# A change to a kernel

A Trainium2 kernel in raw Bass. Each change is traced through the code before it is run; then its result is given, and at the end why.

## The inputs

From the reference program:

~~~python
kernel_name = 'mk_decoder_postln_d2_seqx_r4_c6d460'
~~~

The reference program's inputs, by name, type and shape:

~~~text
x: float32 [4, 512, 512]
ctx_1024: float32 [4, 512, 256]
L0_attn_q_w: float32 [512, 512]
L0_attn_q_b: float32 [512]
L0_attn_k_w: float32 [512, 512]
L0_attn_k_b: float32 [512]
L0_attn_v_w: float32 [512, 512]
L0_attn_v_b: float32 [512]
L0_attn_o_w: float32 [512, 512]
L0_attn_o_b: float32 [512]
L0_xattn_in_proj_w: float32 [512, 256]
L0_xattn_conv_w: float32 [512, 1, 4]
L0_xattn_conv_b: float32 [512]
L0_xattn_x_proj_w: float32 [48, 512]
L0_xattn_dt_proj_w: float32 [512, 16]
L0_xattn_dt_proj_b: float32 [512]
L0_xattn_A_log: float32 [512, 16]
L0_xattn_D: float32 [512]
L0_ffn_w_fc: float32 [1280, 512]
L0_ffn_w_proj: float32 [512, 1280]
L1_attn_weight_qkv: float32 [768, 512]
L1_attn_weight_proj: float32 [512, 512]
L1_xattn_Wq: float32 [512, 2048]
L1_xattn_Wk: float32 [256, 2048]
L1_xattn_Wv: float32 [256, 2048]
L1_xattn_Wo: float32 [2048, 512]
L1_xattn_gq: float32 [128]
L1_xattn_gk: float32 [128]
L1_ffn_lut: float32 [16]
L1_ffn_gate_idx: int32 [1376, 512]
L1_ffn_up_idx: int32 [1376, 512]
L1_ffn_down_idx: int32 [512, 1376]
~~~

## The kernel

This version passes the check below. Parts that the changes do not touch are left out, as marked.

~~~python
from contextlib import ExitStack
import numpy as np
import concourse.bass as bass
from concourse import mybir
F32 = mybir.dt.float32
F32R = mybir.dt.float32r
I32 = mybir.dt.int32
U32 = mybir.dt.uint32
ALU = mybir.AluOpType
ACT = mybir.ActivationFunctionType
AX = mybir.AxisListType
P = 128
B, S, D = 4, 512, 512
KD = D // P
NT = S // P
# ... lines 16 to 26 left out
XH, XD = 16, 128
# ... lines 28 to 43 left out
START = 1
STORED0 = 16
def after(c, per, k):
    return c * per + k
# ... lines 48 to 59 left out
def build(nc, io, stages=5):
# ... lines 61 to 66 left out
    with ExitStack() as ctx:
# ... lines 68 to 205 left out
        def hold(eng):
            eng.sem_inc(passed, 1)
        def ln_first(dve, T, k, free, psum, x, scalar=None):
# ... lines 209 to 211 left out
            else:
                dve.scalar_tensor_tensor(rsum[:, k, :], psum, scalar, x, ALU.mult, ALU.add)\
# ... lines 214 to 217 left out
            hold(dve)
            dve.bn_aggr(mv[:, k, :], st6[:, k, 0:6]).then_inc(ln_moments, 1)
        def ln_pool(pool, T, k):
            pool.wait_ge(ln_moments, START + T + 1)
            hold(pool)
# ... lines 223 to 225 left out
        def ln_last(dve, T, k, dst):
            dve.wait_ge(ln_rstd, START + T + 1)
            dve.tensor_scalar(dst, rsum[:, k, :], mv[:, k, 0:1], rstd[:, k, 0:1],
                              ALU.subtract, ALU.mult).then_inc(ln_out, 1)
# ... lines 230 to 322 left out
        p4 = s4("p4", [P, NT, S])
        w_hi3 = Space(nc, s4.at)("w_hi3", [P, 2, D], F32R); w_lo3 = Space(nc, s4.at + 2 * 4 * D)("w_lo3", [P, 2, D], F32R)
        pT = s4("pT", [P, NT, S])
        sm4 = s4("sm4", [P, 16])
# ... lines 327 to 351 left out
        rs_ready = sem("rs_ready"); p_ready = sem("p_ready")
# ... lines 353 to 381 left out
        def _(sp):
# ... lines 383 to 415 left out
            for c in range(B):
# ... lines 417 to 424 left out
                hold(sp)
# ... lines 426 to 571 left out
        def _(pe):
# ... lines 573 to 828 left out
            if stages >= 4:
# ... lines 830 to 912 left out
                def turn_weights(c, hh):
                    pe.wait_ge(p_ready, START + after(c, 4 * XH, 4 * hh + 4))
                    for k in range(NT):
                        d = bank4(c, "pT", hh, k)
                        for t in range(NT):
                            m = pe.transpose(d[:, t * P:(t + 1) * P], p4[:, t, k * P:(k + 1) * P], ident[:, :])
# ... lines 919 to 1038 left out
        def _(act):
# ... lines 1040 to 1259 left out
            if stages >= 4:
                act.wait_ge(stage_loaded[3], START + L0[3])
                for c in range(B):
                    for p in (c % 2,):
# ... lines 1264 to 1286 left out
                        def exps(hh):
                            for t in range(NT):
                                act.wait_ge(nmax_ready, START + after(c, 4 * XH, 4 * hh + t + 1))
                                act.activation(p4[:, t, :], bank[4 + t][:, :], ACT.Exp, bias=sm4[:, 4 + t:5 + t],
                                               scale=rq[:, hh % 2, 1, t:t + 1], accum_out=sm4[:, 8 + t:9 + t]).then_inc(p_exp, 1)
# ... lines 1292 to 1369 left out
            if stages >= 5:
# ... lines 1371 to 1373 left out
                act.wait_ge(p_ready, START + B * 4 * XH)
# ... lines 1375 to 1418 left out
        def _(dve):
# ... lines 1420 to 1436 left out
            dve.tensor_scalar(A[:, :, :], A[:, :, :], -1.0, None, ALU.mult).then_inc(A_neg, 1)
            dve.tensor_scalar(qbn[:, :], qb[:, :], -1.0, None, ALU.mult).then_inc(A_neg, 1)
# ... lines 1439 to 1441 left out
            def conv(c, et):
                d, free = full("in", c, et)
                dve.wait_ge(du_ready, START + after(c, KI, 0))
                dve.tensor_scalar(u[:, et, :], d[:, :], cw[:, et, KW - 1:KW], None, ALU.mult).then_inc(conv_step, 1)
                for j in range(KW - 2, -1, -1):
                    late = KW - 1 - j
                    dve.wait_ge(conv_step, START + after(c, 3 * KI, 3 * et + late))
                    dve.scalar_tensor_tensor(u[:, et, late:], d[:, 0:S - late], cw[:, et, j:j + 1], u[:, et, late:],
                                             ALU.mult, ALU.add).then_inc(conv_step if j else free, 1)
# ... lines 1451 to 1471 left out
            def unit(c, U):
# ... lines 1473 to 1476 left out
                for n in range(2):
                    dve.wait_ge(dA_ready, START + 2 * G + n + 1)
                    dve.tensor_tensor_scan(h[:, s, n, :], bank[2 + n][:, :], h[:, s, n, :], 0.0,
                                           ALU.mult, ALU.add).then_inc(scanned, 1)
# ... lines 1481 to 1483 left out
                dve.tensor_tensor(h[:, s, :, :], h[:, s, :, :], Cb[:, w % 2, :, :], ALU.mult).then_inc(hC_ready, 1)
            def key_value(c, g):
                d, free = full("kv", c, g // 3)
                a = g % 3 * (P + 2)
                dve.tensor_tensor(kvb[:, g, :], d[:, a:a + P], blockmask[:, :], ALU.mult).then_inc(kv_masked, 1)
                m = dve.tensor_tensor(ksb[:, g, :], hmask[:, g, :], d[:, a + P:a + P + 1].to_broadcast([P, H0]), ALU.mult)
# ... lines 1490 to 1497 left out
            def attended(c, g):
                d, free = full("at", c, g)
                dve.wait_ge(*FREED["spread", c, g])
                dve.tensor_tensor(er[:, g // 2, g % 2, :], d[:, :], er[:, g // 2, g % 2, :], ALU.mult).then_inc(free, 1)
# ... lines 1502 to 1507 left out
            def gated(c):
                for et in range(KI):
                    dve.wait_ge(y_added, START + after(c, NU, NU - KI + et + 1))
                    dve.wait_ge(silu_ready, START + after(c, 2, et // 2 + 1))
                    dve.tensor_tensor(yacc[:, et, :], bank[4 + et][:, :], yacc[:, et, :], ALU.mult).then_inc(y_gated, 1)
# ... lines 1513 to 1523 left out
            dve.tensor_scalar(parts[:, 0:1], parts[:, 0:1], -1.0, None, ALU.mult).then_inc(parts_set, 1)
            for j in range(3):
                dve.tensor_scalar(pick[:, j, :], ones[0:6, :], parts[:, 1 + j:2 + j], None, ALU.mult)
            for et in range(KI):
                dve.tensor_scalar(diagD[:, et, :], ident[:, :], Dc[:, et:et + 1], None, ALU.mult).then_inc(D_ready, 1)
            dve.wait_ge(parts_set, START + 3)
            dve.wait_ge(rows_hi, START + 1)
            dve.scalar_tensor_tensor(rows[:, :], rows[:, :], parts[:, 0:1], rows_in[0:6, :], ALU.mult, ALU.add).then_inc(rows_ready, 1)
# ... lines 1532 to 1593 left out
            if stages >= 2:
# ... lines 1595 to 1599 left out
                dve.tensor_scalar(am[:, 1, 0:2], bank[6][:, 0:2], 1.0 / (D * F0), 1e-5, ALU.mult, ALU.max).then_inc(thr_set, 1)
                dve.wait_ge(thr_set, START + 1)
                dve.tensor_scalar(am[:, 1, 2:4], am[:, 1, 0:2], 0.7, None, ALU.mult).then_inc(thr_set, 1)
                dve.wait_ge(thr_set, START + 2)
                dve.tensor_scalar(am[:, 0, 2:4], am[:, 1, 2:4], -1.0, None, ALU.mult).then_inc(thr_set, 1)
# ... lines 1605 to 1615 left out
                for c in range(B):
                    for p in (c % 2,):
# ... lines 1618 to 1620 left out
                        for f in range(KF0):
                            dve.wait_ge(a_done, START + A0[1] + after(c, PER_A[1], 4 + f + 1))
                            dve.wait_ge(h_ready, START + after(c, KF0, max(0, f - 1)))
                            dve.tensor_tensor(h2[:, f % 2, :], hr[:, f % 2, :], hr[:, f % 2, :], ALU.mult).then_inc(h2_ready, 1)
# ... lines 1625 to 1632 left out
            if stages >= 3:
                dve.wait_ge(stage_loaded[2], START + L0[2])
                for c in range(B):
                    for p in (c % 2,):
# ... lines 1637 to 1653 left out
                        def attend(c, b):
# ... lines 1655 to 1660 left out
                            dve.tensor_tensor(s, s, r.rearrange("p (n a) -> p n a", a=1).to_broadcast([P, H0, b + 1]),
                                              ALU.mult).then_inc(p3_ready, 1)
# ... lines 1663 to 1666 left out
                            dve.tensor_tensor(dst, weight(b, 0), part(c, 0, (QPK + 1) * HD, 1).to_broadcast([P, KVH, QPK, HD]), ALU.mult)\
# ... lines 1668 to 1708 left out
            if stages >= 4:
                dve.wait_ge(stage_loaded[3], START + L0[3])
                dve.tensor_tensor(g2[:, 2:3], g2[:, 0:1], g2[:, 1:2], ALU.mult).then_inc(g2_ready, 1)
# ... lines 1712 to 1728 left out
                def choose(s, m, other, n, done):
                    dve.wait_ge(lut_step, START + 19 * n + done)
                    hold(dve)
# ... lines 1732 to 1763 left out
                        dve.wait_ge(w_rounded, START + KD + k + 1)
                        dve.tensor_tensor(wu_lo[:, k, :], wu[:, k, :], wu_hi[:, k, :], ALU.subtract).then_inc(up_split, 1)
                def y_rest(c):
                    for k in range(KD):
                        dve.wait_ge(a_done, START + A0[4] + after(c, PER_A[4], k + 1))
                        dve.tensor_tensor(y_lo[:, k, :], bank[k][:, :], y_hi[:, k, :], ALU.subtract).then_inc(y_split, 1)
                for c in range(B):
                    for p in (c % 2,):
                        def key_norms(c, g, tiles):
                            for t in tiles:
                                n = 4 * g + t
                                dve.wait_ge(a_done, evicted4(c, "k", g, t))
                                dve.wait_ge(k_sum, START + after(c, 16, max(0, n - 1)))
                                dve.wait_ge(ln_out, START + T0[3] + after(c if g else max(0, c - 1), 4, 0))
                                dve.tensor_tensor(rsum[:, t % 2, :], kt4[:, t, :], kt4[:, t, :], ALU.mult).then_inc(k_square, 1)
                                dve.wait_ge(k_square, START + after(c, 16, n + 1))
                                dve.tensor_reduce(kss[:, t, :], rsum[:, t % 2, :].rearrange("p (n d) -> p n d", d=XD), AX.X, ALU.add)\
                                    .then_inc(k_sum, 1)
                                dve.wait_ge(k_sum, START + after(c, 16, n + 1))
                                dve.tensor_scalar(kss[:, t, :], kss[:, t, :], 1.0 / XD, LN_EPS, ALU.mult, ALU.add).then_inc(k_mean, 1)
                        def key_scale(c, g):
                            for t in range(NT):
                                dve.wait_ge(k_pow, START + after(c, 16, 4 * g + t + 1))
                                v = kt4[:, t, :].rearrange("p (n d) -> p n d", d=XD)
                                dve.tensor_tensor(v, v, kss[:, t, :].rearrange("p (n a) -> p n a", a=1).to_broadcast([P, 4, XD]),
                                                  ALU.mult).then_inc(k_scaled, 1)
                        def query_mean(c, hh):
                            dve.wait_ge(rq_full, START + after(c, XH, hh + 1))
                            dve.wait_ge(p_exp, START + after(c, 4 * XH, max(0, 4 * hh - 4)))
                            dve.tensor_scalar(rq[:, hh % 2, 0, :], bank[3][:, 0:4], 1.0 / XD, LN_EPS, ALU.mult, ALU.add).then_inc(rq_raw, 1)
                        def q_rest(c, hh):
                            dve.wait_ge(a_done, evicted4(c, "q", hh))
                            dve.tensor_tensor(q_lo[:, :], bank[TILES4[c, "q", hh] % 3][:, :], q_hi[:, :], ALU.subtract).then_inc(q_split, 1)
                        def k_rest(c, hh):
                            dve.wait_ge(k_rounded, START + after(c, XH, hh + 1))
                            dve.tensor_tensor(k_lo[:, :], kr[:, :], k_hi[:, :], ALU.subtract).then_inc(k_split, 1)
                        def wxq_rest(n):
                            dve.wait_ge(wxq_rounded, START + n + 1)
                            dve.tensor_tensor(wxq_lo[:, n % 2, :, :], wxq[:, n % 2, :, :], wxq_hi[:, n % 2, :, :], ALU.subtract).then_inc(wxq_split, 1)
                        def wxk_rest(n):
                            dve.wait_ge(wxk_rounded, START + n + 1)
                            dve.tensor_tensor(wxk_lo, wxk[:, :, :], wxk_hi, ALU.subtract).then_inc(wxk_split, 1)
                        def wxv_rest(n):
                            dve.wait_ge(wxv_rounded, START + n + 1)
                            dve.tensor_tensor(wxv_lo, wxv[:, :, :], wxv_hi, ALU.subtract).then_inc(wxv_split, 1)
                        def ctx_rest(n):
                            dve.wait_ge(ctx_rounded, START + n + 1)
                            dve.tensor_tensor(ctx_lo[:, :, :], ctx4[:, :, :], ctx_hi[:, :, :], ALU.subtract).then_inc(ctx_split, 1)
                        def x3_rest(c, ks):
                            for k in ks:
                                dve.wait_ge(a_done, evicted4(c, "x", k))
                                dve.tensor_tensor(x_lo3[:, k, :], bank[TILES4[c, "x", k] % 3][:, :], x_hi3[:, k, :], ALU.subtract).then_inc(x3_split, 1)
                        def out_rest(hh):
                            dve.wait_ge(o_rounded, START + after(c, XH, hh + 1))
                            dve.tensor_tensor(o_lo3[:, hh % 2, :], oT[:, hh, :], o_hi3[:, hh % 2, :], ALU.subtract)
                            dve.tensor_tensor(w_lo3[:, hh % 2, :], woh[:, hh % 2, :], w_hi3[:, hh % 2, :], ALU.subtract).then_inc(o_split, 1)
                        if c == 0:
                            ctx_rest(0)
                            wxk_rest(0)
                            wxv_rest(0)
                            wxq_rest(0)
                            wxq_rest(1)
                            key_norms(0, 0, range(NT))
                            x3_rest(0, range(KD))
                            key_scale(0, 0)
                            q_rest(0, 0)
                            k_rest(0, 0)
                            query_mean(0, 0)
                        for hh in range(XH):
                            for t in range(NT):
                                n = 4 * hh + t
                                dve.wait_ge(v_full, START + V0[3] + after(c, PER_V[3], n + 1))
                                dve.tensor_reduce(sm4[:, t:t + 1], bank[4 + t][:, :], AX.X, ALU.max).then_inc(max_ready, 1)
                                if t == 0:
                                    dve.wait_ge(rq_pow, START + after(c, XH, hh + 1))
                                dve.wait_ge(max_ready, START + after(c, 4 * XH, n + 1))
                                dve.scalar_tensor_tensor(sm4[:, 4 + t:5 + t], sm4[:, t:t + 1], -1.0, rq[:, hh % 2, 1, t:t + 1],
                                                         ALU.mult, ALU.mult).then_inc(nmax_ready, 1)
                            if hh % 4 == 3 and hh < XH - 1:
                                key_scale(c, hh // 4 + 1)
# ... lines 1844 to 1852 stand in the diff
                            if hh % 4 == 0:
                                masks(n)
                            if hh % 4 == 2 and two:
                                second_pair(n + 1)
                            if hh + 1 < XH:
                                k_rest(c, hh + 1)
                                query_mean(c, hh + 1)
                            if hh % 4 == 0:
                                first_pair(n)
                                second_pair(n)
                            if hh % 4 == 1:
                                third_pair(n)
                                fourth_pair(n)
                            if hh % 4 == 1 and two:
                                masks(n + 1)
                                first_pair(n + 1)
                            if hh % 4 == 2 and two:
                                third_pair(n + 1)
                            if hh % 4 == 3 and two:
                                fourth_pair(n + 1)
                            if c == 0 and hh % 4 == 0 and hh // 4 + 1 < GROUPS:
                                wxv_rest(hh // 4 + 1)
                            if c == 0 and hh % 4 == 1 and hh // 4 + 1 < GROUPS:
                                wxk_rest(hh // 4 + 1)
                            if c == 0 and hh + 2 < XH:
                                wxq_rest(hh + 2)
                            if hh % 4 == 2 and hh // 4 < 3:
                                key_norms(c, hh // 4 + 1, range(NT))
                            if hh == 12 and c + 1 < B:
                                ctx_rest(c + 1)
                        if c < B - 1:
                            n = FIRST[c] + sum(LUTS[c])
                            for hh in range(XH):
                                out_rest(hh)
                                if hh == 1:
                                    x3_rest(c + 1, (0, 1))
                                if hh == 2:
                                    x3_rest(c + 1, (2, 3))
                                if 3 <= hh < 7:
                                    key_norms(c + 1, 0, (hh - 3,))
                                if hh == 7:
                                    masks(n)
                                if hh == 8:
                                    key_scale(c + 1, 0)
                                if hh == 9:
                                    first_pair(n)
                                if hh == 10:
                                    second_pair(n)
                                if hh == 11:
                                    q_rest(c + 1, 0)
                                if hh == 12:
                                    third_pair(n)
                                if hh == 13:
                                    k_rest(c + 1, 0)
                                    query_mean(c + 1, 0)
                                if hh == 14:
                                    fourth_pair(n)
                        if c == B - 1 and stages >= 5:
                            split_weights()
                            dve.wait_ge(v_full, START + V0[4])
                            y_rest(0)
                        dve.wait_ge(stored, STORED0 + 48 * B + 16 * c)
                        norms(3, c, lambda t: bank[4 + t][:, :], lambda t: xc[:, p, t, :], lambda t: xo[:, t, :], 0, 4 * XH)
            if stages >= 5:
                for c in range(B):
                    for p in (c % 2,):
                        for f, f0, fw in tiles(F1):
                            dve.wait_ge(a_done, START + A0[4] + after(c, PER_A[4], 4 + f + 1))
                            dve.wait_ge(v_full, START + V0[4] + after(c, PER_V[4], f + 1))
                            dve.tensor_tensor(h5[0:fw, f % 2, :], bank[2 + f % 2][0:fw, :], sg[0:fw, f % 2, :], ALU.mult).then_inc(h5_ready, 1)
                            if c == 0:
                                dve.wait_ge(down_rounded, START + f + 1)
                                dve.tensor_tensor(wdn_lo[0:fw, f, :], wdn[0:fw, f, :], wdn_hi[0:fw, f, :], ALU.subtract)\
                                    .then_inc(down_split, 1)
                            dve.wait_ge(h5_rounded, START + after(c, KF1, f + 1))
                            dve.tensor_tensor(h5_lo[0:fw, f % HR5, :], h5[0:fw, f % 2, :], h5_hi[0:fw, f % HR5, :], ALU.subtract)\
                                .then_inc(h5_split, 1)
                        if c + 1 < B:
                            y_rest(c + 1)
                        dve.wait_ge(stored, STORED0 + 64 * B + 16 * c)
                        norms(4, c, lambda t: bank[4 + t][:, :], lambda t: xc[:, p, t, :], lambda t: xo[:, t, :], 0, KF1)
        @block.gpsimd
        def _(pool):
# ... lines 1936 to 1944 left out
            def inputs(c, et):
                pool.wait_ge(dt_ready, START + after(c, 2, et // 2 + 1))
                pool.wait_ge(u_ready, START + after(c, KI, KI))
                if c:
                    pool.wait_ge(dBu_ready, START + c * NU - KI + et + 1)
                pool.tensor_tensor(du[:, et, :], dt[:, c % 2, et, :], u[:, et, :], ALU.mult).then_inc(du_ready, 1)
            def input_of(c, U):
                w, et = unit_of(U)
                G, W = c * NU + U, c * NW + w
                if et == 0:
                    pool.wait_ge(b_loaded[w % 2], START + 16 * (W // 2 + 1))
                if w == 0:
                    pool.wait_ge(du_ready, START + after(c, KI, et + 1))
                pool.wait_ge(y_added, START + max(0, G - HR + 1))
                pool.wait_ge(hC_ready, START + max(0, G - 2))
                pool.tensor_tensor(h[:, G % HR, :, :], du[:, et:et + 1, :].to_broadcast([P, 2, S]),
                                   Bb[:, w % 2, :, :], ALU.mult).then_inc(dBu_ready, 1)
            for et in range(KI):
                inputs(0, et)
            for c in range(B):
                for U in range(NU):
                    if U in (29, 30, 31):
                        ln_pool(pool, after(c, 8, U - 29), (U - 29) % 2)
                    if U == 0 and c:
                        ln_pool(pool, after(c - 1, 8, 3), 1)
                    if U in (4, 6) and c:
                        ln_pool(pool, after(c - 1, 8, U), 0)
                        ln_pool(pool, after(c - 1, 8, U + 1), 1)
                    if U == 8 and c:
                        store_chunk(0, c - 1)
                    input_of(c, U)
                if c + 1 < B:
                    for et in range(KI):
                        inputs(c + 1, et)
            for t in range(3, 8):
                ln_pool(pool, after(B - 1, 8, t), t % 2)
            store_chunk(0, B - 1)
            def scores_of(c, b):
                for a in range(b + 1):
                    m = pairs_to(b) + a
                    if a == 0:
                        pool.wait_ge(a_done, START + A0[2] + TILES3["qkv", c, b, 1] + 1)
                    pool.wait_ge(sc_ready, START + after(c, PAIRS, max(0, m - 1)))
                    pool.tensor_tensor(prod[:, m % 2, :, :, :], part(c, b, 0, QPK),
                                       part(c, a, QPK * HD, 1).to_broadcast([P, KVH, QPK, HD]), ALU.mult).then_inc(pr_ready, 1)
            def values_of(c, b):
                for a in range(1, b + 1):
                    m = adds_to(b) + a - 1
                    pool.wait_ge(p3_ready, START + after(c, B, b + 1))
                    pool.wait_ge(at_added, START + after(c, ADDS, max(0, m - 1)))
                    pool.tensor_tensor(pv[:, m % 2, :, :, :], weight(b, a),
                                       part(c, a, (QPK + 1) * HD, 1).to_broadcast([P, KVH, QPK, HD]), ALU.mult).then_inc(pv_ready, 1)
            def attention(c):
                if c == 0:
                    scores_of(0, 0)
                    scores_of(0, 1)
                    scores_of(0, 2)
                    values_of(0, 1)
                values_of(c, 2)
                scores_of(c, 3)
                ln_pool(pool, T0[2] + after(c, PER_T[2], 0), 0)
                values_of(c, 3)
                if c + 1 < B:
                    scores_of(c + 1, 0)
                ln_pool(pool, T0[2] + after(c, PER_T[2], 1), 1)
                if c + 1 < B:
                    scores_of(c + 1, 1)
                ln_pool(pool, T0[2] + after(c, PER_T[2], 2), 0)
                if c + 1 < B:
                    values_of(c + 1, 1)
                    scores_of(c + 1, 2)
                ln_pool(pool, T0[2] + after(c, PER_T[2], 3), 1)
                store_chunk(2, c)
            def key_rms(c, g):
                for t in range(NT):
                    pool.wait_ge(k_mean, START + after(c, 16, 4 * g + t + 1))
                    pool.tensor_tensor(kss[:, t, :], kss[:, t, :], mhalf[:, 0:4], ALU.pow).then_inc(k_pow, 1)
            def query_rms(c, hh):
                r = rq[:, hh % 2]
                pool.wait_ge(rq_raw, START + after(c, XH, hh + 1))
                pool.tensor_tensor(r[:, 0, :], r[:, 0, :], mhalf[:, 0:4], ALU.pow).then_inc(rq_one, 1)
# ... lines 2026 to 2031 stand in the diff
                    query_rms(0, 0)
                for hh in range(XH):
                    if hh:
# ... lines 2035 to 2040 stand in the diff
                for t in range(NT):
                    ln_pool(pool, T0[3] + after(c, PER_T[3], t), t % 2)
                store_chunk(3, c)
            for n in range(1, min(stages, 5)):
                if n == 2:
                    for c in range(B):
                        attention(c)
                    continue
                if n == 3:
                    for c in range(B):
                        cross(c)
                    continue
                with pool.Fori(0, B // 2) as i:
                    for p in range(2):
                        c = 2 * i + p
                        for t in range(NT):
                            ln_pool(pool, T0[n] + after(c, PER_T[n], t), t % 2)
                        store_chunk(n, c)
def kernel(**inp):
    import concourse.bacc as bacc
    from concourse.bass_utils import run_bass_kernel_spmd
    def arr(name, *shape):
        a = np.asarray(inp[name])
        return a.reshape(shape) if shape else a
    turned = {"wq": "L0_attn_q_w", "wk": "L0_attn_k_w", "wv": "L0_attn_v_w", "wo": "L0_attn_o_w",
              "w_in": "L0_xattn_in_proj_w", "w_xp": "L0_xattn_x_proj_w", "w_dt": "L0_xattn_dt_proj_w",
              "w_fc": "L0_ffn_w_fc", "w_proj": "L0_ffn_w_proj", "wqkv": "L1_attn_weight_qkv", "wpr": "L1_attn_weight_proj"}
    plain = {"x": "x", "q_b": "L0_attn_q_b", "k_b": "L0_attn_k_b", "v_b": "L0_attn_v_b", "o_b": "L0_attn_o_b",
             "conv_b": "L0_xattn_conv_b", "dt_b": "L0_xattn_dt_proj_b", "D": "L0_xattn_D", "A_log": "L0_xattn_A_log",
             "Wq": "L1_xattn_Wq", "Wk": "L1_xattn_Wk", "Wv": "L1_xattn_Wv", "Wo": "L1_xattn_Wo",
             "gq": "L1_xattn_gq", "gk": "L1_xattn_gk", "lut": "L1_ffn_lut"}
    host = {k: arr(v).T for k, v in turned.items()} | {k: arr(v) for k, v in plain.items()}
    for k in ("q_b", "conv_b", "dt_b", "D"):
        host[k] = host[k].reshape(KD, P).T
    for k in ("gq", "gk"):
        host[k] = host[k].reshape(P, 1)
    host["ctxT"] = arr("ctx_1024").transpose(0, 2, 1)
    host["conv_w"] = arr("L0_xattn_conv_w", DI, KW)
    host["idx"] = np.concatenate([arr(f"L1_ffn_{n}_idx").T.reshape(-1) for n in ("gate", "up", "down")]).reshape(UNITS, P, UL)
    head = np.arange(P) // HD
    host["c_ident"] = np.eye(P, dtype=np.float32)
    host["c_block"] = (head[:, None] == head[None, :]).astype(np.float32)
    host["c_hmask"] = (4 * np.arange(4)[None, :, None] + head[:, None, None] == np.arange(H0)[None, None, :]).astype(np.float32)
    host["c_hexp"] = (np.arange(H0)[:, None] == np.arange(D)[None, :] // HD).astype(np.float32)
    nc = bacc.Bacc("TRN2", target_bir_lowering=False, num_devices=1)
    host = {k: np.ascontiguousarray(v) for k, v in host.items()}
    io = {k: nc.dram_tensor(f"in_{k}", v.shape, mybir.dt.from_np(v.dtype), kind="ExternalInput").ap() for k, v in host.items()}
    io["out"] = nc.dram_tensor("out_x", [B, S, D], F32, kind="ExternalOutput").ap()
    build(nc, io)
    r = run_bass_kernel_spmd(nc, [{f"in_{k}": v for k, v in host.items()}], core_ids=[0])
    return r.results[0]["out_x"]
~~~

## The check

Each version is built for the chip and then run in the instruction-level simulator with its race detector on. The run must end, and the outputs must be finite and agree with the reference within bounds. A version can fail by a data race, a semaphore race, a deadlock, NaN or inf, wrong values, a read of memory that it has not written, or a refusal by the build. The simulator fills memory that was never written with NaN and refuses most reads of bytes that still belong to an earlier tile.

## Change 1, to the kernel above

~~~diff
--- before.py
+++ after.py
@@ -1844,9 +1844,8 @@
                             for t in range(NT):
                                 n = 4 * hh + t
                                 dve.wait_ge(p_exp, START + after(c, 4 * XH, n + 1))
+                                dve.wait_ge(p_ready, START + after(c, 4 * XH, max(0, n - 3)))
                                 dve.reciprocal(sm4[:, 12 + t:13 + t], sm4[:, 8 + t:9 + t]).then_inc(rs_ready, 1)
-                                dve.wait_ge(rs_ready, START + after(c, 4 * XH, n + 1))
-                                dve.tensor_scalar(p4[:, t, :], p4[:, t, :], sm4[:, 12 + t:13 + t], None, ALU.mult).then_inc(p_ready, 1)
                             g, n, two = hh // 4, FIRST[c] + sum(LUTS[c][:hh // 4]), LUTS[c][hh // 4] == 2
                             if hh + 1 < XH:
                                 q_rest(c, hh + 1)
@@ -2026,6 +2025,11 @@
                 pool.wait_ge(rq_one, START + after(c, XH, hh + 1))
                 hold(pool)
                 pool.tensor_scalar(r[:, 1, :], r[:, 0, :], float(XD) ** -0.5, None, ALU.mult).then_inc(rq_pow, 1)
+            def scale_weights(c, hh):
+                for t in range(NT):
+                    pool.wait_ge(rs_ready, START + after(c, 4 * XH, 4 * hh + t + 1))
+                    hold(pool)
+                    pool.tensor_scalar(p4[:, t, :], p4[:, t, :], sm4[:, 12 + t:13 + t], None, ALU.mult).then_inc(p_ready, 1)
             def cross(c):
                 if c == 0:
                     key_rms(0, 0)
@@ -2035,6 +2039,7 @@
                         query_rms(c, hh)
                     if hh % 4 == 3 and hh < XH - 1:
                         key_rms(c, hh // 4 + 1)
+                    scale_weights(c, hh)
                 if c + 1 < B:
                     key_rms(c + 1, 0)
                     query_rms(c + 1, 0)
~~~

### Trace

1. The diff, hunk by hunk.
 - Vector loop, per `hh`, `t`: adds `dve.wait_ge(p_ready, START + after(c, 4 * XH, max(0, n - 3)))` before the reciprocal into `sm4[:, 12 + t]`; removes the `rs_ready` wait and the scaling of `p4[:, t, :]` that incremented `p_ready`.
 - Pool: adds `scale_weights(c, hh)`: waits `rs_ready`, `hold(pool)`, scales `p4[:, t, :]` by `sm4[:, 12 + t]`, increments `p_ready`.
 - `cross`: calls `scale_weights(c, hh)` at the end of each `hh` trip.

2. Operand legality. `p4` and `sm4` come from `s4`, shapes [P, NT, S] and [P, 16]; the kernel has Vector write both and PE read `p4` as a transpose input, so they are SBUF. The Trainium skill's GPSIMD page bars PSUM only. The pool engine already runs `tensor_scalar(r[:, 1, :], r[:, 0, :], float(XD) ** -0.5, None, ALU.mult)`, with an immediate. A [P,1] pointer scalar is the new form here; `ln_pool`'s body is omitted. In-place output equals its input exactly, element by element.

3. Counts on `p_ready`. Before: one increment per (c, hh, t), 64 per c. After: likewise, from pool only. `turn_weights` waits START + 64c + 4hh + 4; the last, hh = 15, c = 3, is START + 256, equal to `act.wait_ge(p_ready, START + B * 4 * XH)`. The count agrees, and the incrementing engine is uniform.

4. Vector's new wait. For c = 0, n = 0..3 it asks START + 0, free. For n = 4 (hh = 1, t = 0) it asks START + 1: pool has scaled (0, t = 0), the prior reader of `sm4[:, 12]`. For n = 7, START + 4, the reader of column 15. For n = 63, START + 60, scale number 59, t = 3. At c = 1, n = 0 it asks START + 64: all of c = 0. At n = 1, again START + 64. So the WAR on each reciprocal column is covered.

5. Does Act overwrite `p4[:, t, :]` early? `exps(hh)` waits `nmax_ready` at 4hh + t + 1 in its printed lines; the waits before it lie in omitted lines. The old reader of `p4` is PE's transpose, which follows `p_ready`; the score tiles land in `bank[4 + t]`, and `d = bank4(c, "pT", hh, k)` is in PSUM. Before the change, Act's exp for hh + 1 needed PE to have transposed p4 of hh. With `nmax_ready` for hh + 1 now set by Vector without having scaled hh, is that still ordered? Vector's max for hh + 1 waits `v_full`, which PE raises after score matmuls. If PE issues scores of hh + 1 before `turn_weights(hh)`, `nmax_ready` gives no order, in either version; the old scaling gave no transpose order either. The order against PE must come from a wait outside the changed text or PE order, and any wait on the transposes implies the scaling too, since PE waits on `p_ready`. All transposes of hh come after the fourth scaling, so this closes transitively.

6. `sm4[:, 8 + t]`: Act's exp for hh + 1 writes the sum that the reciprocal reads. Formerly `p_ready` followed reciprocal completion; now pool's scaling waits `rs_ready`, so `p_ready` still implies it.

7. Removed waits: Vector's own `rs_ready` wait. Later Vector work depending on it? The next reciprocal rewrites column 12 + t at n + 4, after `p_ready` n + 1, which implies `rs_ready` n + 1. `p_exp` is still waited by Vector, so `query_mean` keeps its order.

8. Pool order and deadlock. Trip hh: `query_rms(hh)` if hh, then `key_rms(hh // 4 + 1)` when hh % 4 == 3, then scale. Vector trip hh: max/nmax needing `rq_pow` hh + 1 (pool's `query_rms(hh)`), then `key_scale(hh // 4 + 1)` at hh % 4 == 3 needing `k_pow`, then reciprocals. For hh = 3: pool query_rms(3) is fed by `query_mean(3)` in Vector trip 2; `key_rms(1)` by `key_norms(1)`, end of Vector trip 2; both precede Vector trip 3's waits. Then reciprocals at hh = 3 need p_ready START + 9 to START + 12, scales of trip 2, which precede in pool order. `scale_weights(3)` needs only trip 3's reciprocals. No cycle.

9. Chunk end. Pool after hh = 15: `key_rms(c + 1, 0)`, `query_rms(c + 1, 0)`, then four `ln_pool`, then `store_chunk`. Scale of hh = 15 needs reciprocals of trip 15, issued before Vector's `out_rest`. `out_rest(15)` needs PE context matmuls, after `turn_weights(15)`, fed by scale 15, ahead of `key_rms(c + 1, 0)`. Vector at hh = 8 needs `k_pow`, fed by pool next. Closed.

10. `query_mean(c, hh + 1)` now runs before scale hh finishes; it writes `rq[:, (hh + 1) % 2, 0]`, which the scaling does not touch. `hold(pool)` bumps `passed`, a counter with no printed wait; the existing `ln_pool` does the same after its wait.

11. Stage end: Act's stage-5 wait on `p_ready` START + 256 still implies p4's last writer, now pool. Vector's stage-5 writes (`split_weights`, `y_rest`) may land in s4 bytes; `split_weights` comes after `out_rest`-free trip 15 for c = 3, guarded by waits such as `w_rounded`, and `y_rest(0)` comes after the wait for `v_full` START + V0[4], downstream of Act and PE.

12. Forecast: the riskiest new access is pool's in-place write of `p4`, closed by `rs_ready` (which implies `p_exp`) before it and `p_ready` before the transpose. No fault is found; the version is expected to pass, with the remaining doubt on omitted Act waits.

Verdict before the run: it passes the check (chance of passing: 82 in 100).

### Result

The version passed the check. It also gave the right result on a Trainium2 chip.

## Why change 1 passed

A near version deadlocked:

~~~text
DeadlockException: Deadlock detected!
simulate(): machine quiescent with 22 timeline(s) still parked — deadlock:
  core 0 I-14280: parked on SemWait { wait: SyncWait { sync_type: semaphore, id: 112, ant_name: Some("a_full"), wait_mode: sem_ge_imm, wait_value: Some(166), wait_reg: None }, receive_overhead_ns: 8 }
  core 0 I-19803: parked on SemWait { wait: SyncWait { sync_type: semaphore, id: 230, ant_name: Some("k_pow"), wait_mode: sem_ge_imm, wait_value: Some(6), wait_reg: None }, receive_overhead_ns: 7 }
[cut]
~~~

From that version to this one:

~~~diff
--- before.py
+++ after.py
@@ -2038,7 +2038,7 @@
                     if hh:
                         query_rms(c, hh)
-                    scale_weights(c, hh)
                     if hh % 4 == 3 and hh < XH - 1:
                         key_rms(c, hh // 4 + 1)
+                    scale_weights(c, hh)
                 if c + 1 < B:
                     key_rms(c + 1, 0)
~~~

The easiest place to break was the pool order at `hh % 4 == 3`. In that trip Vector issues the maxima, then `key_scale(c, hh // 4 + 1)`, then the reciprocals that raise `rs_ready`. `key_scale` waits on `k_pow`, which pool's `key_rms` raises. `scale_weights(c, hh)` waits on `rs_ready`. So pool must issue `key_rms(c, hh // 4 + 1)` before `scale_weights(c, hh)`, and this version does.

The near version puts `scale_weights(c, hh)` first. The message's `k_pow` wait for 6 is START + 4 * 1 + 0 + 1: `key_scale(0, 1)`, t = 0, in Vector's trip hh = 3. Pool there likely stands at `rs_ready` 14 (START + 13), while trips 0 to 2 bring it only to 13. The reciprocal that would raise it sits behind the parked `key_scale`, and `key_rms(0, 1)` sits behind pool's wait: a cycle. The `a_full` wait for 166 is likely a victim downstream.

The deciding rule comes from the code: two in-order streams must not each wait for something the other issues later. The added `p_ready` wait does not close a cycle either: at hh = 3 it asks START + 9 to START + 12, raised by the scales of trip 2.

The trace in hindsight. The forecast was right. Step 8 decided it: it set Vector's `key_scale`-then-reciprocals order against pool's `key_rms`-then-scale order at hh = 3, exactly the order that the near version breaks. The counts hold: n = 4, 7 and 63 ask START + 1, START + 4 and START + 60.

Step 12 named the in-place `p4` write as riskiest; the near run shows the order in step 8 was at least as fragile. Step 5 rested on left-out lines for Act's ordering against the transposes, and steps 9 and 11 for `out_rest`'s feed and the stage-5 guards. The passing run, on the simulator and the chip, settles those doubts for this version.

To carry over. When work moves from one engine to another, list the order of waits and increments on both queues in the trip where an extra handshake occurs, and check that neither queue's new wait stands ahead of an increment that the other needs first.
